# A change to a kernel

A Trainium2 kernel in raw Bass. Each change is traced through the code before it is run; then its result is given, and at the end why.

## The inputs

From the reference program:

~~~python
kernel_name = 'mk_macaron_d1_jaxref_r8_d6fcc6'
~~~

The reference program's inputs, by name, type and shape:

~~~text
L0_attn_x: float32 [32, 256, 128]
L0_attn_Wq: float32 [128, 128]
L0_attn_bq: float32 [128]
L0_attn_Wk: float32 [128, 128]
L0_attn_bk: float32 [128]
L0_attn_Wv: float32 [128, 128]
L0_attn_bv: float32 [128]
L0_attn_Wo: float32 [128, 128]
L0_attn_bo: float32 [128]
L0_attn_phase_modulators: float32 [16, 16]
L0_attn_interference_weights: float32 [16]
L0_ffn_cn_w1: float32 [128, 128]
L0_ffn_cn_b1: float32 [128]
L0_ffn_cn_w2: float32 [128, 64]
L0_ffn_cn_b2: float32 [64]
L0_ffn_cn_w3: float32 [64, 32]
L0_ffn_cn_b3: float32 [32]
L0_ffn_cn_w4: float32 [32, 1]
L0_ffn_cn_b4: float32 [1]
L0_ffn_gc_w1: float32 [128, 64]
L0_ffn_gc_b1: float32 [64]
L0_ffn_gc_w2: float32 [64, 32]
L0_ffn_gc_b2: float32 [32]
L0_ffn_gc_w3: float32 [32, 1]
L0_ffn_gc_b3: float32 [1]
L0_ffn_adaptive_range: float32 [1]
~~~

## The kernel

This version passes the check below. Parts that the changes do not touch are left out, as marked.

~~~python
from contextlib import ExitStack
import numpy as np
import concourse.bass as bass
from concourse import mybir
ALU = mybir.AluOpType
ACT = mybir.ActivationFunctionType
AX = mybir.AxisListType
F32 = mybir.dt.float32
I32 = mybir.dt.int32
U32 = mybir.dt.uint32
P = 128
BATCH, SEQ = 32, 256
TOKENS = BATCH * SEQ
TILES = TOKENS // P
HEADS, HD, WL = 16, 8, 16
GROUPS, HPG = 4, 4
STRIP = 32
QUADS, BPQ = BATCH // 4, 4
QTOK = BPQ * SEQ
BANK = 512
SCALE = 1.0 / np.sqrt(HD)
KERR = 2.7e-18 * 1000000.0
LN_EPS = 1e-5
CYCLES = 3
EXACT_ONE_BOUND = 2.4e-4 / KERR
ROW_NORM2 = 129.0
_WIDTHS = [
# ... lines 28 to 33 left out
_EARLY_WIDTHS = [("wq", P), ("wk", P), ("bq", P), ("bk", P), ("iw", WL), ("pm", HEADS * WL)]
def _columns(widths):
    table, at = {}, 0
    for name, width in widths:
        table[name] = (at, width)
        at += width
    return table, at
COL, PARAM_COLS = _columns(_WIDTHS)
EARLY, EARLY_COLS = _columns(_EARLY_WIDTHS)
GQ, GK, GV, GBV, GKB, GQB = 0, P, 2 * P, 2 * P + STRIP, 2 * P + 2 * STRIP, 2 * P + 2 * STRIP + HPG
GKA = GQB + 1
GCOLS = GKA + 1
def col(params, name, k=0, n=None):
    a, w = COL[name] if name in COL else EARLY[name]
    return params[:, a + k:a + k + (w if n is None else n)]
class Store:
    pass
class Load:
    def __init__(self, nc, ctx, s, x_in, params_in, early_in):
        def sem(name):
            return ctx.enter_context(nc.semaphore(name))
# ... lines 55 to 57 left out
        early = ctx.enter_context(nc.sbuf_tensor("early", [P, EARLY_COLS], F32))
        scratch = ctx.enter_context(nc.sbuf_tensor("guard_scratch", [P, 5 * P], F32))
        angle = ctx.enter_context(nc.sbuf_tensor("guard_angle", [P, 3, HEADS * WL], F32))
        turns = ctx.enter_context(nc.sbuf_tensor("guard_turns", [P, HEADS * WL], I32))
        tops = ctx.enter_context(nc.sbuf_tensor("guard_tops", [P, 4], F32))
        psum = ctx.enter_context(nc.psum_tensor("guard_psum", [P, BANK], F32))
        x_tiles = x_in.rearrange("b (u p) f -> p (b u) f", p=P)
        def sync(sp):
            sp.dma_start(early[:], early_in).then_inc(early_loaded, 16)
            for c in range(s.x_chunks):
                n = TILES // s.x_chunks
                if c == 1:
                    sp.dma_start(s.params[:], params_in).then_inc(params_loaded, 16)
                sp.dma_start(s.x[:, c * n:(c + 1) * n, :], x_tiles[:, c * n:(c + 1) * n, :]).then_inc(s.x_loaded[c], 16)
        def vector(dve):
            nc.vector.memset(scratch[:, 0:P], 1.0).then_inc(ones_set, 1)
# ... lines 74 to 121 left out
        def tensor(pe):
            pe.wait_ge(ones_set, 2)
            pe.wait_ge(squares_ready, 1)
            nc.tensor.matmul(psum[:, 0:2 * P], scratch[:, 0:P], scratch[:, P:3 * P], start=True,
                             stop=True).then_inc(sums_ready, 1)
        def scalar(act):
            act.wait_ge(angle_ready, 1)
            nc.scalar.activation(angle[:, 1, :], angle[:, 0, :], ACT.Sin).then_inc(sine_ready, 1)
            act.wait_ge(sine_ready, 1)
        def vector_late(dve):
            dve.wait_ge(params_loaded, 16)
            ar = col(s.params, "arange")
            nc.vector.tensor_scalar(s.ffn_consts[:, 0:1], ar, 0.3, None, ALU.mult).then_inc(step, 1)
            nc.vector.tensor_scalar(s.ffn_consts[:, 1:2], ar, 0.7, None, ALU.mult).then_inc(step, 1)
            nc.vector.tensor_scalar(s.ffn_consts[:, 2:3], col(s.params, "b4"), 0.5, None, ALU.mult).then_inc(step, 1)
            nc.vector.tensor_scalar(s.ffn_consts[:, 3:4], col(s.params, "gb3"), 0.5, None, ALU.mult).then_inc(step, 1)
            dve.wait_ge(step, 18)
        self.params_loaded = params_loaded
        self.sync, self.vector, self.tensor, self.scalar, self.vector_late = sync, vector, tensor, scalar, vector_late
ST = 16
STEPS = CYCLES * TILES // ST
NORM_GROUPS = TILES // 8
class Norm:
    def __init__(self, nc, ctx, s, tag, psum, bank, keep=None):
        def sem(name):
            return ctx.enter_context(nc.semaphore(f"{name}_{tag}"))
        def sb(name, shape):
            return ctx.enter_context(nc.sbuf_tensor(f"{name}_{tag}", shape, F32))
# ... lines 150 to 163 left out
    def moments_of(self, dve, g):
        nc = self.nc
        if g:
            dve.wait_ge(self.moments_ready, 8 * g)
        for k in range(8):
            nc.vector.bn_stats(self.stats[:, k, :], self.s.x[:, 8 * g + k, :]).then_inc(self.stats_ready, 1)
        for k in range(8):
            dve.wait_ge(self.stats_ready, 8 * g + k + 1)
            nc.vector.bn_aggr(self.moments[:, 8 * g + k, :], self.stats[:, k, :]).then_inc(self.moments_ready, 1)
    def root(self, act, g):
        act.wait_ge(self.moments_ready, 8 * g + 8)
        self.nc.scalar.activation(self.std[:, 8 * g:8 * g + 8], self.moments[:, 8 * g:8 * g + 8, 1], ACT.Sqrt,
                                  bias=self.s.eps[:]).then_inc(self.std_ready, 1)
    def scalars(self, dve, g):
# ... lines 178 to 184 left out
        if self.dve_tiles:
            self.await_scalars(dve, g)
            for k in self.dve_tiles:
                ins = self.nc.vector.tensor_scalar(*self.tile(g, k), ALU.mult, ALU.add)
            ins.then_inc(self.dve_normed, 1)
    def await_scalars(self, eng, g):
        eng.wait_ge(self.scalars_ready, g + 1)
        if g >= self.held:
            eng.wait_ge(self.turned_ready, g - 1)
    def tile(self, g, k):
        t = 8 * g + k
        return (self.normed[:, 8 * (g % self.held) + k, :], self.s.x[:, t, :], self.rstd[:, t:t + 1],
                self.shift[:, t:t + 1])
    def normalise_pool(self, pool, g):
        self.await_scalars(pool, g)
        for k in self.pool_tiles:
            ins = self.nc.gpsimd.tensor_scalar(*self.tile(g, k), ALU.mult, ALU.add)
        ins.then_inc(self.pool_normed, 1)
    def normalise_act(self, act, g):
        self.await_scalars(act, g)
        for k in self.act_tiles:
            dst, rows, rstd, shift = self.tile(g, k)
            ins = self.nc.scalar.activation(dst, rows, ACT.Identity, bias=shift, scale=rstd)
        ins.then_inc(self.act_normed, 1)
    def turn(self, pe, g):
        pe.wait_ge(self.pool_normed, g + 1)
        pe.wait_ge(self.act_normed, g + 1)
        if self.dve_tiles:
            pe.wait_ge(self.dve_normed, g + 1)
        if g >= 2:
            pe.wait_ge(self.ft_ready, g - 1)
        for k in range(8):
            b = self.bank + 2 * (g % 2) + k // 4
            ins = self.nc.tensor.transpose(self.psum[:, b, (k % 4) * P:(k % 4 + 1) * P],
                                           self.normed[:, 8 * (g % self.held) + k, :], col(self.s.params, "ident"))
        ins.then_inc(self.turned_ready, 1)
# ... lines 221 to 233 left out
def norm_phase(nc, s, tag, normed, inputs=None):
    with ExitStack() as ctx:
        psum = ctx.enter_context(nc.psum_tensor(f"ln_psum_{tag}", [P, 4, BANK], F32))
# ... lines 237 to 239 left out
        if load:
            @block.sync
            def _(sp):
                load.sync(sp)
        @block.vector
        def _(dve):
            if load:
                load.vector(dve)
            for g in range(NORM_GROUPS + 1):
                if g < NORM_GROUPS:
                    if load:
                        dve.wait_ge(s.x_loaded[g * s.x_chunks // NORM_GROUPS], 16)
                    norm.moments_of(dve, g)
                if g:
                    norm.scalars(dve, g - 1)
            if load:
                load.vector_late(dve)
        @block.scalar
        def _(act):
            if load:
                load.scalar(act)
            for g in range(NORM_GROUPS + 2):
                if g < NORM_GROUPS:
                    norm.root(act, g)
                if 1 <= g <= NORM_GROUPS:
                    norm.normalise_act(act, g - 1)
                if g >= 2:
                    norm.put(act, g - 2, s.row_sums)
            act.wait_ge(norm.ft_ready, NORM_GROUPS)
        @block.gpsimd
        def _(pool):
            for g in range(NORM_GROUPS):
                norm.normalise_pool(pool, g)
        @block.tensor
        def _(pe):
            if load:
                load.tensor(pe)
                pe.wait_ge(load.params_loaded, 16)
            for g in range(NORM_GROUPS):
                norm.turn(pe, g)
def ffn_phase(nc, s, tag, normed, out):
    with ExitStack() as ctx:
        def sem(name):
            return ctx.enter_context(nc.semaphore(f"{name}_{tag}"))
        def sb(name, shape):
            return ctx.enter_context(nc.sbuf_tensor(f"{name}_{tag}", shape, F32))
# ... lines 286 to 299 left out
        psum = ctx.enter_context(nc.psum_tensor(f"ffn_psum_{tag}", [P, 8, BANK], F32))
# ... lines 301 to 304 left out
        def fresh_tiles(u):
            return bass.ds((u % 2) * ST, ST)
        def h2_of(u, c, n):
            return bass.ds((u % 2) * 2 + c, n)
        def chunk_cols(t, c, n=1):
            return bass.ds((t % 4) * (4 * BANK) + c * BANK, n * BANK)
        def iterations(eng, body, context_layer=None):
            for t in range(4):
                body(t, 0, t, False, t % 2)
                if context_layer is not None and t < 3:
                    context_layer(t)
            for t in range(4, 8):
                body(t, 0, 3, True, t % 2)
            with eng.Fori(4, STEPS // 2) as k:
                for odd in range(2):
                    body(k * 2 + odd, 0, 3, True, odd)
            for t in range(STEPS, STEPS + 3):
                body(t, t - STEPS + 1, 3, False, t % 2)
        @block.tensor
        def _(pe):
            def context_layer(k):
                if k:
                    pe.wait_ge(g_act, k)
                w, rows, hidden = (("gw1", P, s.row_sums), ("gw2", 64, g1), ("gw3", STRIP, g2))[k]
                nc.tensor.matmul(psum[0:(64, STRIP, P)[k], TURN + k % 2, 0:BATCH], col(p, w)[0:rows, :],
                                 hidden[0:rows, :], start=True, stop=True).then_inc(g_mm, 1)
            def turn(t, half, odd):
                if half == 0:
                    pe.wait_ge(rows_ready, t - 3)
                if not isinstance(t, int) or t > 4 or half:
                    pe.wait_ge(ft_ready, (t - 4) * 2 + half)
                for k in range(8):
                    ins = nc.tensor.transpose(psum[:, TURN + k // 4, (k % 4) * P:(k % 4 + 1) * P],
                                              fresh[:, odd * ST + half * 8 + k, :], col(p, "ident"))
                ins.then_inc(turned_ready, 1)
# ... lines 340 to 374 left out
            def layer1(t, half, turns):
                if turns:
                    pe.wait_ge(ft_ready, (t - 4) * 2 + half + 1)
                for c in (2 * half, 2 * half + 1):
                    ins = nc.tensor.matmul(psum[:, L1 + c % 2, :], col(p, "w1"), s.ft[:, chunk_cols(t, c)],
                                           start=True, stop=True)
                ins.then_inc(l1_ready, 1)
# ... lines 382 to 386 left out
        def _(act):
            def context_layer(k):
                act.wait_ge(g_mm, k + 1)
                dst, rows, func, bias, scale = (
                    (g1, 64, ACT.Gelu, col(p, "gb1"), 1.0 / SEQ),
                    (g2, STRIP, ACT.Gelu, col(p, "gb2"), 1.0),
                    (gt, P, ACT.Tanh, s.ffn_consts[:, 3:4], 0.5))[k]
                nc.scalar.activation(dst[0:rows, :], psum[0:rows, TURN + k % 2, 0:BATCH], func, bias=bias[0:rows, :],
                                     scale=scale).then_inc(g_act, 1)
            def put(t, half):
                act.wait_ge(turned_ready, (t - 4) * 2 + half + 1)
                nc.scalar.copy(s.ft[:, chunk_cols(t, 2 * half, 2)],
                               psum[:, TURN:TURN + 2, :].rearrange("p a q -> p (a q)")).then_inc(ft_ready, 1)
            def body(t, lo, hi, turns, odd):
                if hi >= 3:
                    u = t - 3
                    act.wait_ge(l4_ready, u + 1)
                    if not isinstance(t, int) or u >= 4:
                        act.wait_ge(coef_ready, u - 3)
                    nc.scalar.activation(th[:, bass.ds((u % 4) * ST, ST)], psum[:, L4, 0:ST], ACT.Tanh, bias=s.ffn_consts[:, 2:3],
                                         scale=0.5).then_inc(tanh_ready, 1)
                if turns:
                    put(t, 0)
                if lo <= 1 <= hi:
                    act.wait_ge(l2_ready, t)
                    nc.scalar.activation(h2[:, h2_of(t - 1, 0, 2), :], psum[:, L2:L2 + 2, :], ACT.Gelu,
                                         bias=col(p, "b2")).then_inc(h2_ready, 1)
                if turns:
                    put(t, 1)
                if lo <= 0:
                    hidden1(t, 0)
                if lo <= 2 <= hi:
                    act.wait_ge(l3_ready, t - 1)
                    nc.scalar.activation(h3[:], psum[:, L3, :], ACT.Gelu, bias=col(p, "b3")).then_inc(h3_ready, 1)
                if lo <= 0:
                    hidden1(t, 1)
            def hidden1(t, half):
                act.wait_ge(l1_ready, t * 2 + half + 1)
                nc.scalar.activation(h1[:, 2 * half:2 * half + 2, :], psum[:, L1:L1 + 2, :], ACT.Gelu,
                                     bias=col(p, "b1")).then_inc(h1_ready, 1)
            iterations(act, body, context_layer)
            if norm:
                for g in range(NORM_GROUPS + 2):
                    if g < NORM_GROUPS:
                        norm.root(act, g)
                    if 1 <= g <= NORM_GROUPS:
                        norm.normalise_act(act, g - 1)
                    if g >= 2:
                        norm.put(act, g - 2)
                act.wait_ge(norm.ft_ready, NORM_GROUPS)
        @block.gpsimd
        def _(pool):
            with pool.Fori(0, STEPS - 4) as u:
                pool.wait_ge(rows_ready, u + 1)
                nc.gpsimd.tensor_copy(normed[:, bass.ds((u % 4) * ST, ST), :],
                                      fresh[:, fresh_tiles(u), :]).then_inc(rows_kept, 1)
            if norm:
                for g in range(NORM_GROUPS):
                    norm.normalise_pool(pool, g)
        @block.vector
        def _(dve):
# ... lines 448 to 465 left out
            TWIST = ((0, 2, ALU.add), (1, 3, ALU.subtract), (2, 0, ALU.subtract), (3, 1, ALU.add))
            def cycle(u, first):
                product(u, first)
                if not (isinstance(u, int) and u < 2):
                    dve.wait_ge(rows_kept, u - 1)
                    dve.wait_ge(turned_ready, (u - 1) * 2)
                for dst, src, op in TWIST:
                    ins = nc.vector.tensor_tensor(fresh[:, fresh_tiles(u), dst * STRIP:(dst + 1) * STRIP],
                                                  normed[:, bass.ds((u % 4) * ST, ST), dst * STRIP:(dst + 1) * STRIP],
                                                  prod[:, :, src * STRIP:(src + 1) * STRIP], op)
                ins.then_inc(rows_ready, 1)
# ... lines 477 to 486 left out
            def last_cycle(u, k):
                dve.wait_ge(rows_kept, u - 3)
                xs = s.x[:, k * ST:(k + 1) * ST, :]
                product(u, False)
                dve.wait_ge(half_added, k + 1)
                for dst, src, op in TWIST:
                    part = xs[:, :, dst * STRIP:(dst + 1) * STRIP]
                    ins = nc.vector.scalar_tensor_tensor(out=part, in0=prod[:, :, src * STRIP:(src + 1) * STRIP],
                                                         scalar=(0.5 if op == ALU.add else -0.5), in1=part,
                                                         op0=ALU.mult, op1=ALU.add)
                ins.then_inc(x_ready, 1)
# ... lines 498 to 509 left out
        @block.sync
        def _(sp):
            if out is None:
                sp.wait_ge(x_ready, 4)
            else:
                out_tiles = out.rearrange("b (u p) f -> p (b u) f", p=P)
                for k in range(4):
                    sp.wait_ge(x_ready, k + 1)
                    sp.dma_start(out_tiles[:, k * ST:(k + 1) * ST, :], s.x[:, k * ST:(k + 1) * ST, :]).then_inc(stored, 16)
                sp.wait_ge(stored, 16 * 4)
BODIES = QUADS * GROUPS
PAIRS, HPP = 2, 2
PAIR_CELLS = HPP * WL // 2
CELLS = PAIRS * PAIR_CELLS
V1 = HD + 1
OFFLOADED = (6, 14, 18, 26, 30)
PASSES_IN = (
# ... lines 527 to 535 left out
PASS_COUNT = 6
ACT_BODY = 2 * CELLS - len(OFFLOADED)
VEC_SLOT = 4
EXP_TOP = 64 * 2 ** 23
MANTISSA, ONE_BITS, EXPONENT = 0x007FFFFF, 0x3F800000, 0x7F800000
QE, QW, QM, QQ = 37.6797618, 1.54356314, -1.70058876, 14.9355406
def units_through(c):
    return 2 * (c + 1) - sum(1 for at in OFFLOADED if at <= c)
TURNS = [c for c in range(CELLS) for _ in range(1 if c in OFFLOADED else 2)]
assert GROUPS * len(TURNS) % 4 == 0
def slot_of(turn, phase):
    return (phase * len(TURNS) + turn) % 4
def slots_of(c, phase):
    return [slot_of(n, phase) for n, at in enumerate(TURNS) if at == c]
AT = (("st1", (1, 1, 2, 3)), ("k", (4,)), ("q", (5,)), ("turn", (7,)), ("v", (8,)), ("wo", (9,)),
      ("nat", (10, 11, 12, 12, 16, 17, 20, 20)), ("peak", (22,)), ("st0", (24, 24, 28, 28)))
AT_FIRST = (("natx", (0, 0, 1, 1)), ("peakx", (2, 2)), ("st1", (3, 3, 4, 4)), ("k", (5,)), ("q", (6,)), ("v", (8,))) + AT[6:]
def plan_of(first, last):
    plan = [[] for _ in range(CELLS)]
    for kind, cells in AT_FIRST if first else AT:
        for n, c in enumerate(cells):
# ... lines 557 to 568 left out
            elif kind in ("k", "q", "v", "peak") and not last:
                plan[c].append((kind, 0))
    return plan
PROLOGUE = ([("k", 0), ("q", 0)] + [("nat", (0, b)) for b in range(BPQ)] + [("peak", 0)] +
            [("st", (0, b)) for b in range(BPQ)] + [("v", 0)])
BURSTS_FIRST = sum(len(c) for c in plan_of(True, False))
BURSTS = sum(len(c) for c in plan_of(False, False))
assert len(PROLOGUE) % 2 == 0 and BURSTS_FIRST % 2 == 0 and BURSTS % 2 == 0
def place(kind, k, first, last):
    return [x for c in plan_of(first, last) for x in c].index((kind, k))
def bursts_before(i):
    if isinstance(i, int) and i == 0:
        return len(PROLOGUE)
    return (i - 1) * BURSTS + (len(PROLOGUE) + BURSTS_FIRST)
def attention_phase(nc, s):
    with ExitStack() as ctx:
        def sem(name):
            return ctx.enter_context(nc.semaphore(name))
        def sb(name, shape, dt=F32):
            return ctx.enter_context(nc.sbuf_tensor(name, shape, dt))
        staged, work_ready, work_used = sem("staged"), sem("work_ready"), sem("work_used")
        exp_done, vec_exp_done, cell_done = sem("exp_done"), sem("vec_exp_done"), sem("cell_done")
        pass_done, pv_used, v_ready = sem("pass_done"), sem("pv_used"), sem("v_ready")
        zeros_set, sums_ready, fold_step, folded = sem("zeros_set"), sem("z_ready"), sem("fold_step"), sem("folded")
        wo_staged, part_ready = sem("wo_staged"), sem("part_ready")
        rows = sb("rows", [P, QTOK])
        gp = sb("gp", [P, GCOLS])
        wo_now = sb("wo_now", [STRIP + 1, P])
        km = sb("km", [P, BPQ, SEQ])
        qs = sb("qs", [P, BPQ, SEQ])
        v_next = sb("v_next", [P, BPQ, 2, HPG, STRIP])
        v_now = sb("v_now", [P, BPQ, 2, HPG, STRIP])
        peak = sb("peak", [P, BPQ, 2, P])
        st = sb("st", [P, PAIRS, HPP, BPQ, BANK])
        v_const = sb("v_const", [P, BPQ, 2, PAIRS, STRIP])
        ex = sb("ex", [P, VEC_SLOT + 1, BPQ, 2, SEQ])
        bits = sb("bits", [P, BPQ * BANK], U32)
        frac = sb("frac", [P, BPQ * BANK], U32)
        turned = sb("turned", [P, WL // 2, 8, STRIP])
        sums = sb("sums", [P, WL // 2, 8, HPP])
        gain = sb("gain", [P, WL // 2, 8, HPP])
# ... lines 610 to 613 left out
        psum = ctx.enter_context(nc.psum_tensor("att_psum", [P, 8, BANK], F32))
        PV = 4
        block = ctx.enter_context(nc.Block())
        p = s.params
        def body_loop(body):
            for n in range(BODIES):
                body(n, n == 0, n == BODIES - 1, n % GROUPS)
        def taken(eng):
            return eng.If(eng.value_load(s.cos_is_one[0:1, 0:1], min_val=0, max_val=1) == 1)
        def zero(x):
            return isinstance(x, int) and x <= 0
        @block.gpsimd
        def _(pool):
            with taken(pool):
                nc.gpsimd.memset(peak[:], 0.0).then_inc(zeros_set, 1)
                nc.gpsimd.memset(v_next[:], 0.0).then_inc(zeros_set, 1)
                pool.wait_ge(zeros_set, 2)
                nc.gpsimd.memset(att_t[STRIP:STRIP + 1], 1.0 / GROUPS).then_inc(zeros_set, 1)
                pool.wait_ge(zeros_set, 3)
                for j in range(HPG):
                    at = (j % HPP) * V1 + HD
                    nc.gpsimd.memset(v_next[:, :, :, j, at:at + 1], 1.0).then_inc(zeros_set, 1)
        @block.sync
        def _(sp):
            with taken(sp):
                def stage(i, used):
                    if used is not None:
                        sp.wait_ge(work_used, used)
                    sp.dma_start(gp[:], s.groups_in[:, bass.ds((i % GROUPS) * GCOLS, GCOLS)]).then_inc(staged, 16)
                    sp.dma_start(rows[:], s.ft[:, bass.ds((i // GROUPS) * QTOK, QTOK)]).then_inc(staged, 16)
                stage(0, None)
                stage(1, PROLOGUE.index(("v", 0)) + 1)
                stage(2, bursts_before(0) + place("v", 0, True, False) + 1)
                with sp.Fori(1, BODIES - 2) as i:
                    stage(i + 2, bursts_before(i) + (place("v", 0, False, False) + 1))
        @block.scalar
        def _(act):
            with taken(act):
                scale = act.alloc_register("channel_scale")
                nc.scalar.activation(table_call[:], s.eps[:], ACT.Exp)
                def body(i, first, last, phase):
                    for turn, c in enumerate(TURNS):
                        pair, within = c // PAIR_CELLS, c % PAIR_CELLS
                        slot = slot_of(turn, phase)
                        k = sorted(slots_of(c, phase)).index(slot)
                        w = 2 * (within // HPP) + k
                        act.reg_load(scale, s.chan_scale[0:1, bass.ds(
                            phase * (HPG * WL) + (pair * HPP + c % HPP) * WL + w, 1)].bitcast(I32))
                        if turn == 0:
                            act.wait_ge(work_used, PROLOGUE.index(("st", (0, BPQ - 1))) + 1 if first else bursts_before(i))
                        elif within == 0 and TURNS[turn - 1] != c:
                            act.wait_ge(work_used, bursts_before(i) + (place("st", (1, BPQ - 1), first, last) + 1))
                        read = TURNS[turn - 4]
                        if turn >= 4:
                            act.wait_ge(cell_done, i * CELLS + (read + 1))
                        elif not first:
                            act.wait_ge(cell_done, (i - 1) * CELLS + (read + 1))
                        nc.scalar.activation(ex[:, slot].rearrange("p b k q -> p (b k q)"),
                                             st[:, pair, c % HPP].rearrange("p b q -> p (b q)"), ACT.Exp,
                                             scale=scale).then_inc(exp_done, 1)
                body_loop(body)
        @block.tensor
        def _(pe):
            with taken(pe):
                def burst(kind, k, n, slot, i, first, last):
                    if not isinstance(n, int) or n >= 2:
                        pe.wait_ge(work_used, n - 1)
                    n0 = bursts_before(i) if not zero(i + 1) else 0
                    def at(kind, k):
                        return PROLOGUE.index((kind, k)) if zero(i + 1) else place(kind, k, first, last)
                    if kind in ("k", "q"):
                        if kind == "k":
# ... lines 686 to 695 left out
                    elif kind in ("nat", "natx"):
                        h, b = k
                        if k == (0, 0):
                            pe.wait_ge(work_used, n0 + (at("q", 0) + 1))
                        for qc in range(2):
                            for jj in range(HPP):
# ... lines 702 to 705 left out
                    elif kind == "peak":
                        pe.wait_ge(work_used, n)
                        for t in range(8):
                            ins = nc.tensor.transpose(psum[:, slot + t // 4, (t % 4) * P:(t % 4 + 1) * P],
                                                      peak[:, t // 2, t % 2, :], col(p, "ident"))
                    elif kind == "peakx":
                        if k == 0:
                            pe.wait_ge(work_used, n)
                        for t in range(4):
                            ins = nc.tensor.transpose(psum[:, slot, t * P:(t + 1) * P], peak[:, 2 * k + t // 2, t % 2, :],
                                                      col(p, "ident"))
                    elif kind == "st":
                        h, b = k
                        if k == (0, 0) or (first and k == (1, 0)):
                            pe.wait_ge(work_used, n)
                        for kc in range(2):
                            for jj in range(HPP):
                                strip = slice((h * HPP + jj) * STRIP, (h * HPP + jj + 1) * STRIP)
                                ins = nc.tensor.matmul(psum[:, slot + jj, kc * SEQ:(kc + 1) * SEQ],
                                                       km[strip, b, kc * P:(kc + 1) * P], qs[strip, b, :],
                                                       start=(kc == 0), stop=(kc == 1), skip_group_check=True)
                    elif kind == "turn":
                        pe.wait_ge(folded, i * 4)
# ... lines 729 to 731 left out
                    elif kind == "wo":
                        pe.wait_ge(work_used, n if last else n0 + (at("turn", 0) + 1))
                        pe.wait_ge(wo_staged, i)
                        for t in range(8):
                            ins = nc.tensor.matmul(psum[:, slot + t // 4, (t % 4) * P:(t % 4 + 1) * P],
                                                   att_t[:, t // 2, (t % 2) * P:(t % 2 + 1) * P], wo_now[:],
                                                   start=(t % 4 == 0), stop=(t % 4 == 3), skip_group_check=True)
                    ins.then_inc(work_ready, 1)
                def pv(i, c, phase):
                    h, jj, within = c // PAIR_CELLS, c % HPP, c % PAIR_CELLS
                    pe.wait_ge(exp_done, i * ACT_BODY + units_through(c))
                    slots = sorted(slots_of(c, phase))
                    if c in OFFLOADED:
                        order = OFFLOADED.index(c)
                        pe.wait_ge(vec_exp_done, i * len(OFFLOADED) + (order + 1))
                        slots.append(VEC_SLOT)
                    group = i * WL + c // HPP
                    if jj == 0 and not (isinstance(i, int) and group < 4):
                        pe.wait_ge(pv_used, group - 3)
                    if within == 0:
                        pe.wait_ge(v_ready, (i * PAIRS + h) * 2 + 2)
                    bank = PV + (c // HPP) % 4
                    for kc in range(2):
                        for b in range(BPQ):
                            ins = nc.tensor.matmul(psum[STRIP * b:STRIP * (b + 1), bank, :],
                                                   v_now[:, b, kc, h * HPP + jj, :],
                                                   ex[:, slots[0]:slots[1] + 1:slots[1] - slots[0], b, kc, :],
                                                   start=(jj == 0 and kc == 0), stop=(jj == 1 and kc == 1))
                    if c in OFFLOADED:
                        power = (bits, frac)[order % 2][:].bitcast(F32).rearrange("p (b k q) -> p b k q", b=BPQ, k=2)
                        for kc in range(2):
                            for b in range(BPQ):
                                ins = nc.tensor.matmul(psum[STRIP * b:STRIP * (b + 1), bank, SEQ:2 * SEQ],
                                                       v_const[:, b, kc, h, :], power[:, b, kc, :],
                                                       start=False, stop=False, skip_group_check=True)
                    ins.then_inc(cell_done, 1)
                for n, (kind, k) in enumerate(PROLOGUE):
                    burst(kind, k, n, 2 * (n % 2), -1, False, False)
                def body(i, first, last, phase):
                    n0, u = bursts_before(i), 0
                    for c, bursts in enumerate(plan_of(first, last)):
                        for kind, k in bursts:
                            burst(kind, k, n0 + u, 2 * (u % 2), i, first, last)
                            u += 1
                        pv(i, c, phase)
                body_loop(body)
                n0 = bursts_before(BODIES - 1) + 6
                for u, kind in enumerate(("turn", "wo")):
                    burst(kind, 0, n0 + u, 2 * (u % 2), BODIES, False, True)
        @block.vector
        def _(dve):
            with taken(dve):
                def evacuate(kind, k, n, slot, i, first, last):
                    dve.wait_ge(work_ready, n + 1)
                    banks = psum[:, slot:slot + 2, :]
                    n0 = bursts_before(i) if not zero(i + 1) else 0
                    def at(kind, k):
                        return PROLOGUE.index((kind, k)) if zero(i + 1) else place(kind, k, first, last)
                    if kind == "k":
                        dve.wait_ge(staged, (i + 1) * 32 + 32)
                        ins = nc.vector.tensor_scalar(km[:].rearrange("p b q -> p (b q)"),
                                                      banks.rearrange("p a q -> p (a q)"), gp[:, GKA:GKA + 1], None, ALU.add)
                    elif kind == "q":
                        ins = nc.vector.tensor_scalar(qs[:].rearrange("p b q -> p (b q)"),
                                                      banks.rearrange("p a q -> p (a q)"), gp[:, GQB:GQB + 1], None, ALU.add)
                    elif kind == "v":
                        src = psum[:, slot, 0:2 * P].rearrange("p (t h j d) -> p t h j d", t=8, h=PAIRS, j=HPP)
                        bias = gp[:, GBV:GBV + STRIP].rearrange("p (o h j d) -> p o h j d", o=1, h=PAIRS, j=HPP)
                        to = v_next[:].rearrange("p b k (h j) s -> p (b k) h j s", j=HPP)
                        for jj in range(HPP):
                            ins = nc.vector.tensor_tensor(to[:, :, :, jj, jj * V1:jj * V1 + HD], src[:, :, :, jj, :],
                                                          bias[:, :, :, jj, :].to_broadcast([P, 8, PAIRS, HD]), ALU.add)
                    elif kind in ("nat", "natx"):
                        h, b = k
                        to = peak[:, b].rearrange("p c (j s) -> p j c s", s=STRIP)[:, h * HPP:(h + 1) * HPP, :, 0]
                        ins = nc.vector.tensor_reduce(to, banks.rearrange("p j (c q) -> p j c q", c=2), AX.X, ALU.max,
                                                      negate=True)
                    elif kind == "peak":
                        dve.wait_ge(work_used, n0 + (at("q", 0) + 1))
                        strips = slice(0, P // 2 if zero(i + 1) else P)
                        all_q = qs[strips].rearrange("p b q -> p (b q)")
                        ins = nc.vector.tensor_tensor(all_q, all_q, psum[strips, slot:slot + 2, :].rearrange("p a q -> p (a q)"),
                                                      ALU.add)
                    elif kind == "peakx":
                        dve.wait_ge(work_used, PROLOGUE.index(("q", 0)) + 1)
                        some_q = qs[P // 2:P, 2 * k:2 * k + 2].rearrange("p b q -> p (b q)")
                        ins = nc.vector.tensor_tensor(some_q, some_q, psum[P // 2:P, slot, :], ALU.add)
                    elif kind == "st":
                        h, b = k
                        if b == 0 and h == 1 and not first:
                            dve.wait_ge(exp_done, i * ACT_BODY)
                        if b == 0 and h == 0 and not zero(i + 1):
                            dve.wait_ge(exp_done, i * ACT_BODY + units_through(PAIR_CELLS - 1))
                        ins = nc.vector.tensor_copy(st[:, h, :, b, :], banks)
                    elif kind == "turn":
# ... lines 827 to 829 left out
                    elif kind == "wo":
                        cols = s.x[:, bass.ds(((i - 1) // GROUPS) * (2 * BPQ), 2 * BPQ), :].rearrange("p t f -> p (t f)")
                        dve.wait_ge(work_used, n - 2)
                        ins = nc.vector.tensor_tensor(cols, cols, banks.rearrange("p a q -> p (a q)"), ALU.add)
                    ins.then_inc(work_used, 1)
                def exp_pass(name, i, order):
                    c = OFFLOADED[order]
                    unit = i * len(OFFLOADED) + order
                    n, h = unit * (PASS_COUNT - 1), c // PAIR_CELLS
                    whole, part_of = (bits, frac) if order % 2 == 0 else (frac, bits)
                    e = ex[:, VEC_SLOT].rearrange("p b k q -> p (b k q)")
# ... lines 841 to 843 left out
                    if name == "I":
                        dve.wait_ge(work_used, bursts_before(i) + (BPQ if h else 0))
                        if not fresh:
                            dve.wait_ge(vec_exp_done, unit)
                            if order == 0 and len(OFFLOADED) % 2 == 1:
                                dve.wait_ge(cell_done, before)
                        w = 2 * ((c % PAIR_CELLS) // HPP) + 1
                        factor = s.chan_bits[:, bass.ds((i % GROUPS) * (HPG * WL) + (h * HPP + c % HPP) * WL + w, 1)]
                        nc.vector.tensor_scalar(whole[:], st[:, h, c % HPP].rearrange("p b q -> p (b q)"), factor,
                                                float(EXP_TOP), ALU.mult, ALU.add).then_inc(pass_done, 1)
                    elif name == "M":
                        dve.wait_ge(pass_done, n + 1)
                        if not fresh:
                            dve.wait_ge(cell_done, before)
                        nc.vector.tensor_scalar(part_of[:], whole[:], MANTISSA, ONE_BITS, ALU.bitwise_and,
                                                ALU.bitwise_or).then_inc(pass_done, 1)
# ... lines 860 to 876 left out
                def transpose_out(i, g):
                    group = i * WL + g
                    dve.wait_ge(cell_done, group * HPP + HPP)
                    if g % 4 == 0 and not zero(group):
                        dve.wait_ge(folded, i * 4 + g // 4)
# ... lines 882 to 893 left out
                def weight(i, half):
                    h = i * 4 + half
                    n = i * 16 + half * 4
                    dve.wait_ge(fold_step, n + 1)
                    nc.vector.tensor_tensor(both, both, gain[:].rearrange("p w c (j o) -> p (w c) j o", o=1)
                                            .to_broadcast([P, 64, HPP, HD]), ALU.mult).then_inc(fold_step, 1)
                def tree(i, half):
# ... lines 901 to 906 left out
                    dve.wait_ge(fold_step, n + 4)
                    to = att[:, :, (half // 2) * 16:(half // 2) * 16 + 16].rearrange("p c (j d) -> p c j d", d=HD)
                    pair = both[:, 0:8], both[:, 8:16]
                    if half % 2 == 0:
                        nc.vector.tensor_tensor(to, *pair, ALU.add).then_inc(folded, 1)
                    else:
                        nc.vector.tensor_tensor(part[:], *pair, ALU.add).then_inc(part_ready, 1)
                        dve.wait_ge(part_ready, i * 2 + (half + 1) // 2)
                        dve.wait_ge(folded, h)
                        nc.vector.tensor_tensor(to, to, part[:], ALU.add).then_inc(folded, 1)
                def stage_wo(i):
                    nc.vector.tensor_copy(wo_now[:], p[0:STRIP + 1, bass.ds(COL["wo"][0] + ((i - 1) % GROUPS) * P, P)]
                                          ).then_inc(wo_staged, 1)
                def stage_v(h, used):
                    dve.wait_ge(work_used, used)
                    nc.vector.tensor_copy(v_now[:, :, :, h * HPP:(h + 1) * HPP, :].rearrange("p b k j s -> p (b k) (j s)"),
                                          v_next[:, :, :, h * HPP:(h + 1) * HPP, :].rearrange("p b k j s -> p (b k) (j s)")
                                          ).then_inc(v_ready, 1)
                    nc.vector.tensor_scalar(v_const[:, :, :, h, :].rearrange("p b k s -> p (b k) s"),
                                            v_next[:, :, :, h * HPP, :].rearrange("p b k s -> p (b k) s"), QE, None,
                                            ALU.mult).then_inc(v_ready, 1)
                for n, (kind, k) in enumerate(PROLOGUE):
                    if (kind, k) == ("nat", (0, 0)):
                        dve.wait_ge(zeros_set, 1)
                    if (kind, k) == ("v", 0):
                        dve.wait_ge(zeros_set, 3 + HPG)
                    evacuate(kind, k, n, 2 * (n % 2), -1, False, False)
                for h in range(PAIRS):
                    stage_v(h, PROLOGUE.index(("v", 0)) + 1)
                def body(i, first, last, phase):
                    n0, u = bursts_before(i), 0
                    for c, bursts in enumerate(plan_of(first, last)):
                        for kind, k in bursts:
# ... lines 940 to 943 left out
                        if c == 6 and not first:
                            dve.wait_ge(cell_done, i * CELLS)
                            stage_v(1, bursts_before(i))
                        if c == 31 and not last:
                            dve.wait_ge(cell_done, i * CELLS + PAIR_CELLS)
                            stage_v(0, n0 + (place("v", 0, first, last) + 1))
                        if c == 3 and not first:
                            weight(i - 1, 3)
# ... lines 952 to 970 left out
                for u, kind in enumerate(("turn", "wo")):
                    evacuate(kind, 0, n0 + u, 2 * (u % 2), BODIES, False, True)
                dve.wait_ge(work_used, n0 + 2)
def attention_general_phase(nc, s):
    with ExitStack() as ctx:
        def sem(name):
            return ctx.enter_context(nc.semaphore(name))
        def sb(name, shape, dt=F32):
            return ctx.enter_context(nc.sbuf_tensor(name, shape, dt))
# ... lines 980 to 996 left out
        psum = ctx.enter_context(nc.psum_tensor("g_psum", [P, 8, BANK], F32))
        KQ, V, QK, PT, OUT, AT, RES = 0, 1, 2, 3, 4, 5, 7
        block = ctx.enter_context(nc.Block())
        p = s.params
        def loops(eng, head, channel, head_end, batch_end):
            flag = eng.value_load(s.cos_is_one[0:1, 0:1], min_val=0, max_val=1)
            with eng.If(flag == 0):
                with eng.Fori(0, BATCH) as b:
                    with eng.Fori(0, HEADS) as h:
                        n = b * HEADS + h
                        head(b, h, n)
                        with eng.Fori(0, WL) as w:
                            channel(h, w, b * (HEADS * WL) + h * WL + w)
                        head_end(b, h, n)
                    batch_end(b)
        def nothing(*_):
            pass
        @block.sync
        def _(sp):
            with sp.If(sp.value_load(s.cos_is_one[0:1, 0:1], min_val=0, max_val=1) == 0):
                sp.dma_start(all_groups[:], s.groups_in).then_inc(g_loaded, 16)
        @block.vector
        def _(dve):
            def done():
                nc.vector.drain()
            def head(b, h, n):
                dve.wait_ge(g_loaded, 16)
                nc.vector.tensor_copy(gp[:], all_groups[:, bass.ds((h // HPG) * GCOLS, GCOLS)]).then_inc(g_staged, 1)
                nc.vector.tensor_copy(rows[:], s.ft[:, bass.ds(b * SEQ, SEQ)]).then_inc(g_staged, 1)
                done()
# ... lines 1027 to 1039 left out
            def channel(h, w, r):
# ... lines 1041 to 1064 left out
                done()
                nc.vector.tensor_reduce(negmax[:], x[:], AX.X, ALU.max, negate=True).then_inc(g_shifted, 1)
                dve.wait_ge(g_exps, r * 2 + 2)
                nc.vector.reciprocal(gain[:, 0, :], total[:])
# ... lines 1069 to 1075 left out
            def head_end(b, h, n):
                dve.wait_ge(g_turned, n + 1)
                nc.vector.tensor_copy(probs[:], psum[:, PT, :].rearrange("p (a q) -> p a q", a=2)).then_inc(g_probs, 1)
                dve.wait_ge(g_heads_out, n + 1)
                nc.vector.tensor_copy(att[:, :, bass.ds(h * HD, HD)],
                                      psum[:, OUT, 0:2 * HD].rearrange("p (a d) -> p a d", a=2)).then_inc(g_head_in, 1)
            def batch_end(b):
                dve.wait_ge(g_att_turned, b + 1)
                for a in range(2):
                    nc.vector.tensor_copy(att_t[:, a], psum[0:STRIP, AT + a, :].rearrange("p (g q) -> p g q", g=GROUPS)
                                          ).then_inc(g_att_in, 1)
                cols = s.x[:, bass.ds(b * 2, 2), :]
                nc.vector.tensor_tensor(cols, cols, col(p, "bo").rearrange("p (o f) -> p o f", o=1)
                                        .to_broadcast([P, 2, P]), ALU.add)
                done()
                dve.wait_ge(g_result, b + 1)
                nc.vector.tensor_tensor(cols, cols, psum[:, RES, 0:2 * P].rearrange("p (a f) -> p a f", a=2),
                                        ALU.add).then_inc(g_added, 1)
            loops(dve, head, channel, head_end, batch_end)
        @block.scalar
        def _(act):
            def channel(h, w, r):
                act.wait_ge(g_angles, r + 1)
                nc.scalar.activation(sine[:], angle[:], ACT.Sin).then_inc(g_sines, 1)
                act.wait_ge(g_shifted, r + 1)
                for a in range(2):
                    nc.scalar.activation(e[:, a, :], x[:, a, :], ACT.Exp, bias=negmax[:, a:a + 1],
                                         accum_out=total[:, a:a + 1]).then_inc(g_exps, 1)
            loops(act, nothing, channel, nothing, nothing)
        @block.tensor
        def _(pe):
            def head(b, h, n):
                pe.wait_ge(g_staged, n * 2 + 2)
                nc.tensor.matmul(psum[:, KQ, 0:SEQ], gp[:, GK:GK + P], rows[:], start=True, stop=False,
                                 skip_group_check=True)
                nc.tensor.matmul(psum[:, KQ, SEQ:2 * SEQ], gp[:, GQ:GQ + P], rows[:], start=False, stop=True,
                                 skip_group_check=True)
                for k in range(2):
                    ins = nc.tensor.matmul(psum[:, V, k * STRIP:(k + 1) * STRIP], rows[:, k * P:(k + 1) * P],
                                           gp[:, GV:GV + STRIP], start=(k == 0), stop=(k == 1), skip_group_check=True)
                ins.then_inc(g_projected, 1)
                pe.wait_ge(g_operands, n * 3 + 3)
                for a in range(2):
                    ins = nc.tensor.matmul(psum[:, QK, a * SEQ:(a + 1) * SEQ], qs[:, a * P:(a + 1) * P], km[:],
                                           start=(a == 0), stop=(a == 1), skip_group_check=True)
                ins.then_inc(g_scores, 1)
            def head_end(b, h, n):
                pe.wait_ge(g_mixed, n * (2 * WL) + 2 * WL)
                for a in range(2):
                    for k in range(2):
                        ins = nc.tensor.transpose(psum[:, PT, k * SEQ + a * P:k * SEQ + (a + 1) * P],
                                                  mix[:, a, k * P:(k + 1) * P], col(p, "ident"))
                ins.then_inc(g_turned, 1)
                pe.wait_ge(g_probs, n + 1)
                for a in range(2):
                    for k in range(2):
                        ins = nc.tensor.matmul(psum[:, OUT, a * HD:(a + 1) * HD], probs[:, k, a * P:(a + 1) * P],
                                               v[:, k, :], start=(a == 0 and k == 0), stop=(k == 1), skip_group_check=True)
                ins.then_inc(g_heads_out, 1)
            def batch_end(b):
                pe.wait_ge(g_head_in, b * HEADS + HEADS)
                for a in range(2):
                    for g in range(GROUPS):
                        ins = nc.tensor.transpose(psum[0:STRIP, AT + a, g * P:(g + 1) * P],
                                                  att[:, a, g * STRIP:(g + 1) * STRIP], col(p, "ident"))
                ins.then_inc(g_att_turned, 1)
                pe.wait_ge(g_att_in, b * 2 + 2)
                for a in range(2):
                    for g in range(GROUPS):
                        ins = nc.tensor.matmul(psum[:, RES, a * P:(a + 1) * P], att_t[:, a, g, :],
                                               col(p, "wo", g * P, P)[0:STRIP, :], start=(a == 0 and g == 0),
                                               stop=(g == GROUPS - 1), skip_group_check=True)
                ins.then_inc(g_result, 1)
                pe.wait_ge(g_added, b + 1)
            loops(pe, head, nothing, head_end, batch_end)
def build(nc, x_in, params_in, early_in, groups_in, out):
    with ExitStack() as ctx:
        def sb(name, shape, dt=F32):
            return ctx.enter_context(nc.sbuf_tensor(name, shape, dt))
        s = Store()
        s.x_chunks = 8
        s.x_loaded = [ctx.enter_context(nc.semaphore(f"x_loaded_{c}")) for c in range(s.x_chunks)]
# ... lines 1158 to 1168 left out
        with nc.sbuf_tensor("normed_a", [P, TILES, P], F32) as normed:
# ... lines 1170 to 1173 left out
        with nc.sbuf_tensor("normed_c", [P, TILES, P], F32) as normed:
            norm_phase(nc, s, "c", normed)
            ffn_phase(nc, s, "c", normed, out)
def strip_columns(w):
    w = np.asarray(w)
    out = np.zeros(w.shape[:-1] + (GROUPS, HPG, STRIP), w.dtype)
    out[..., 1:1 + HD] = w.reshape(w.shape[:-1] + (GROUPS, HPG, HD))
    return out.reshape(w.shape[:-1] + (GROUPS, P))
def lay_out(d):
    f = np.float32
    par, early = np.zeros((P, PARAM_COLS), f), np.zeros((P, EARLY_COLS), f)
    def put(name, value, rows=P):
        array, a = (par, COL[name][0]) if name in COL else (early, EARLY[name][0])
        array[:rows, a:a + value.shape[-1]] = value
# ... lines 1188 to 1217 left out
    par[STRIP, COL["wo"][0]:COL["wo"][0] + GROUPS * P] = np.tile(d["bo"], GROUPS)
# ... lines 1219 to 1231 left out
def kernel(**inputs):
# ... lines 1233 to 1240 left out
    for name, a in (("x", np.ascontiguousarray(d["x"])), ("params", par), ("early", early), ("groups", grp)):
        arrays[f"in_{name}_dram"] = a
        args.append(nc.dram_tensor(f"in_{name}_dram", a.shape, mybir.dt.from_np(a.dtype), kind="ExternalInput").ap())
    args.append(nc.dram_tensor("out_dram", (BATCH, SEQ, P), F32, kind="ExternalOutput").ap())
# ... lines 1245 to 1248 left out
~~~

## The check

Each version is built for the chip and then run in the instruction-level simulator with its race detector on. The run must end, and the outputs must be finite and agree with the reference within bounds. A version can fail by a data race, a semaphore race, a deadlock, NaN or inf, wrong values, a read of memory that it has not written, or a refusal by the build. The simulator fills memory that was never written with NaN and refuses most reads of bytes that still belong to an earlier tile.

## Change 1, to the kernel above

~~~diff
--- before.py
+++ after.py
@@ -590,7 +590,7 @@
         exp_done, vec_exp_done, cell_done = sem("exp_done"), sem("vec_exp_done"), sem("cell_done")
         pass_done, pv_used, v_ready = sem("pass_done"), sem("pv_used"), sem("v_ready")
         zeros_set, sums_ready, fold_step, folded = sem("zeros_set"), sem("z_ready"), sem("fold_step"), sem("folded")
-        wo_staged, part_ready = sem("wo_staged"), sem("part_ready")
+        wo_staged, part_ready, v_moved = sem("wo_staged"), sem("part_ready"), sem("v_moved")
         rows = sb("rows", [P, QTOK])
         gp = sb("gp", [P, GCOLS])
         wo_now = sb("wo_now", [STRIP + 1, P])
@@ -641,11 +641,29 @@
                         sp.wait_ge(work_used, used)
                     sp.dma_start(gp[:], s.groups_in[:, bass.ds((i % GROUPS) * GCOLS, GCOLS)]).then_inc(staged, 16)
                     sp.dma_start(rows[:], s.ft[:, bass.ds((i // GROUPS) * QTOK, QTOK)]).then_inc(staged, 16)
+                def move_v(h, used):
+                    sp.wait_ge(work_used, used)
+                    sp.dma_start(v_now[:, :, :, h * HPP:(h + 1) * HPP, :].rearrange("p b k j s -> p (b k) (j s)"),
+                                 v_next[:, :, :, h * HPP:(h + 1) * HPP, :].rearrange("p b k j s -> p (b k) (j s)")
+                                 ).then_inc(v_moved, 16)
+                def next_v(i):
+                    return bursts_before(i) + place("v", 0, i == 0, False) + 1
                 stage(0, None)
+                sp.wait_ge(zeros_set, 3 + HPG)
+                for h in range(PAIRS):
+                    move_v(h, PROLOGUE.index(("v", 0)) + 1)
                 stage(1, PROLOGUE.index(("v", 0)) + 1)
-                stage(2, bursts_before(0) + place("v", 0, True, False) + 1)
-                with sp.Fori(1, BODIES - 2) as i:
-                    stage(i + 2, bursts_before(i) + (place("v", 0, False, False) + 1))
+                for i in range(BODIES - 1):
+                    if i:
+                        sp.wait_ge(cell_done, i * CELLS)
+                        move_v(1, bursts_before(i))
+                    if i + 2 < BODIES:
+                        stage(i + 2, next_v(i))
+                    sp.wait_ge(cell_done, i * CELLS + PAIR_CELLS)
+                    move_v(0, next_v(i))
+                sp.wait_ge(cell_done, (BODIES - 1) * CELLS)
+                move_v(1, bursts_before(BODIES - 1))
+                sp.wait_ge(v_moved, BODIES * PAIRS * 16)
         @block.scalar
         def _(act):
             with taken(act):
@@ -749,7 +767,8 @@
                     if jj == 0 and not (isinstance(i, int) and group < 4):
                         pe.wait_ge(pv_used, group - 3)
                     if within == 0:
-                        pe.wait_ge(v_ready, (i * PAIRS + h) * 2 + 2)
+                        pe.wait_ge(v_ready, i * PAIRS + h + 1)
+                        pe.wait_ge(v_moved, (i * PAIRS + h + 1) * 16)
                     bank = PV + (c // HPP) % 4
                     for kc in range(2):
                         for b in range(BPQ):
@@ -795,6 +814,8 @@
                         ins = nc.vector.tensor_scalar(qs[:].rearrange("p b q -> p (b q)"),
                                                       banks.rearrange("p a q -> p (a q)"), gp[:, GQB:GQB + 1], None, ALU.add)
                     elif kind == "v":
+                        if not zero(i + 1):
+                            dve.wait_ge(v_moved, (i + 1) * PAIRS * 16)
                         src = psum[:, slot, 0:2 * P].rearrange("p (t h j d) -> p t h j d", t=8, h=PAIRS, j=HPP)
                         bias = gp[:, GBV:GBV + STRIP].rearrange("p (o h j d) -> p o h j d", o=1, h=PAIRS, j=HPP)
                         to = v_next[:].rearrange("p b k (h j) s -> p (b k) h j s", j=HPP)
@@ -919,9 +940,6 @@
                                           ).then_inc(wo_staged, 1)
                 def stage_v(h, used):
                     dve.wait_ge(work_used, used)
-                    nc.vector.tensor_copy(v_now[:, :, :, h * HPP:(h + 1) * HPP, :].rearrange("p b k j s -> p (b k) (j s)"),
-                                          v_next[:, :, :, h * HPP:(h + 1) * HPP, :].rearrange("p b k j s -> p (b k) (j s)")
-                                          ).then_inc(v_ready, 1)
                     nc.vector.tensor_scalar(v_const[:, :, :, h, :].rearrange("p b k s -> p (b k) s"),
                                             v_next[:, :, :, h * HPP, :].rearrange("p b k s -> p (b k) s"), QE, None,
                                             ALU.mult).then_inc(v_ready, 1)
~~~

### Trace

1. The hunks in order:
   - `sem("v_moved")` adds one semaphore.
   - The sync block gains `move_v` (a DMA `v_next` -> `v_now`, +16 on `v_moved`) and `next_v`. The `Fori` of `stage` calls becomes a Python loop that interleaves the moves, ending with a wait of 1024.
   - `pv` waits `v_ready >= i*2+h+1` and `v_moved >= (i*2+h+1)*16`.
   - The evacuation of "v" in a body waits `v_moved >= (i+1)*32`.
   - `stage_v` loses its copy to `v_now` and one `v_ready` increment.

2. Legality of the DMA. Both sides are SBUF and F32, [128, 8, 64] in view, with the partitions alone in dim 0. For h=0 the `(j s)` run covers strips 0 and 1, for h=1 strips 2 and 3, contiguous in each. No dtype change and no transpose, so an SP DMA is allowed. No new tensor is allocated, so space does not move.

3. First contents of `v_next`. Pool increments `zeros_set` by 1+1+1+4 = 7, and SP waits `3 + HPG` = 7. The "v" evacuation of the prologue is signalled through `work_used`, and `move_v` waits `PROLOGUE.index(("v", 0)) + 1`. That entry is the last: 2 + 4 + 1 + 4 gives index 11, so the wait is 12. Both the memsets and the evacuation are complete before the first read.

4. Number of moves. The prologue has 2; the loop i=0..30 gives 31 of h=0 and 30 of h=1 (i=1..30); the tail gives 1. That is 64 moves, or 1024. The last wait is 32*2*16 = 1024, and PE at i=31, h=1 also waits 1024. The totals agree.

5. `v_ready` after the removal. `stage_v` now increments once per half: prologue h=0 and h=1 give 2, body 0 at c=31 gives 3, body 1 at c=6 gives 4. PE wants 1, 2, 3, 4 at (0,0), (0,1), (1,0), (1,1). These match, and `v_const` is covered by them.

6. Overwriting `v_now` while PE reads it. Before body i, `move_v(1)` waits `cell_done >= i*32`, so all cells of body i-1 are done. The move of h=0 for body i+1 waits `i*32+16`, the end of pair 0 in body i. Each half has been consumed before it is replaced. At the tail, i=31 waits 992. Closed by those waits.

7. Overwriting `v_next` while a DMA reads it. The body-i evacuation waits `(i+1)*32`. For i=0 it is 32, both prologue moves; for i=1 it is 64, four moves. Each of these is the full sum of everything issued by then, because the next move of h=0 waits `next_v(i)`, which this evacuation itself raises. The read is therefore protected at the full count.

8. Possible deadlock. In body 1, the "v" evacuation at cell 8 needs 64. This needs `move_v(1)` of i=1, whose conditions are `cell_done >= 32` and `work_used >= bursts_before(1)`, both met without cell 8 of body 1. The SP order before it is `move_v(0)` for body 1, which needs `cell_done >= 16` and the "v" burst of body 0. `stage(2)` before that needs the same burst. `stage(1)` comes after the prologue moves, and neither prologue move waits for anything in body 0. For the last body, `move_v(1)` needs 992. No circle appears in the printed lines.

9. Staging. `stage(i+2)` still waits the "v" burst of body i, the same threshold as before: i=0 gives the first-plan place, i=1..29 the other plan. With `if i + 2 < BODIES` the last staged body is 31. The staged count is unchanged. Putting the loop in Python only unrolls it.

10. Does each `v_moved` wait name a unique set of increments? In the prologue the loop issues
   - `move_v(0, 12)`: wait `work_used >= 12`, DMA, +16
   - `move_v(1, 12)`: the same wait, already met, DMA, +16

   Nothing between them waits for the first DMA. PE at body 0, cell 0 executes `pe.wait_ge(v_moved, 16)`, meaning the h=0 half. Both DMAs can be in flight then. The DMA page of the Trainium skill says each of the up to 16 engines posts its own +1, completion is not FIFO per issuing engine, and two DMAs in flight sharing one semaphore can satisfy a wait before the first has landed. For example 10 increments of h=0 and 6 of h=1 reach 16.

11. Could another PE wait cover it? At cell 0 PE also waits `exp_done`, whose producer reads `st`, and `v_ready >= 1`, whose producer is the DVE multiply into `v_const`. Neither producer waits on `v_moved`. The DVE wait of 32 belongs to the "v" evacuation in body 0, at cell 8, and PE's cell 0 does not depend on it. The suspicion stands: the wait of 16 does not identify the first DMA.

12. A middle trip, i=1. Before it SP issues `move_v(0)` (total 48) after `cell_done >= 16` and body 0's "v", then waits `cell_done >= 32` and `work_used >= bursts_before(1)` and issues `move_v(1)` (total 64). PE at body 1, cell 0 waits 48. Neither SP wait depends on the earlier move finishing, since PE's cells 16..31 of body 0 need only 32. So 48 can be met by 32 plus a mixture of both moves. In time the earlier move has had 16 cells to finish, but no semaphore states it. Body 31 repeats this with threshold 1008. By contrast PE's h=1 waits, 32, 64, ..., 1024, count both halves, and any next move of h=0 is issued only after the evacuation of step 7 has waited for the same total.

13. Contrast with `staged`: it also carries two DMAs, but the printed wait is `(i + 1) * 32 + 32`, the total of both. The `x_loaded` chunks each have their own semaphore. The odd multiples of 16 on `v_moved` are a new kind of wait here.

14. Weighing. Counts, overwrites and progress close. What remains is the shared completion semaphore with intermediate thresholds, present from body 0 on every schedule, since SP issues the two moves back to back. The consequent early read of `v_now` is the same fault seen as data, and the wait itself is met first. The forecast is a semaphore race on `v_moved`, at PE's wait for 16. Some doubt remains over whether the detector treats DMAs from one queue as ordered.

Verdict before the run: it fails with a semaphore race (chance of passing: 17 in 100).

### Result

The version failed with a semaphore race.

~~~text
SemaphoreRace: PE (I-8195) waits for semaphore $171 v_moved >= 16, which can be met by SP (I-2080) (incremented it to 16) and also by SP (I-2082) (incremented it to 32): on hardware the wait may pass after either.
~~~

## Trying a fix

Steps 10 and 11 found this: SP (I-2080) and SP (I-2082) are the prologue moves of h=0 and h=1, and PE's wait is `v_moved >= 16`. Step 12's waits for 48 to 1008 share the slip. A semaphore per half makes every wait a full total.

~~~diff
--- before.py
+++ after.py
@@ -591,5 +591,6 @@
         pass_done, pv_used, v_ready = sem("pass_done"), sem("pv_used"), sem("v_ready")
         zeros_set, sums_ready, fold_step, folded = sem("zeros_set"), sem("z_ready"), sem("fold_step"), sem("folded")
-        wo_staged, part_ready, v_moved = sem("wo_staged"), sem("part_ready"), sem("v_moved")
+        wo_staged, part_ready = sem("wo_staged"), sem("part_ready")
+        v_moved = [sem(f"v_moved_{h}") for h in range(PAIRS)]
         rows = sb("rows", [P, QTOK])
         gp = sb("gp", [P, GCOLS])
@@ -646,5 +647,5 @@
                     sp.dma_start(v_now[:, :, :, h * HPP:(h + 1) * HPP, :].rearrange("p b k j s -> p (b k) (j s)"),
                                  v_next[:, :, :, h * HPP:(h + 1) * HPP, :].rearrange("p b k j s -> p (b k) (j s)")
-                                 ).then_inc(v_moved, 16)
+                                 ).then_inc(v_moved[h], 16)
                 def next_v(i):
                     return bursts_before(i) + place("v", 0, i == 0, False) + 1
@@ -664,5 +665,6 @@
                 sp.wait_ge(cell_done, (BODIES - 1) * CELLS)
                 move_v(1, bursts_before(BODIES - 1))
-                sp.wait_ge(v_moved, BODIES * PAIRS * 16)
+                for h in range(PAIRS):
+                    sp.wait_ge(v_moved[h], BODIES * 16)
         @block.scalar
         def _(act):
@@ -769,5 +771,5 @@
                     if within == 0:
                         pe.wait_ge(v_ready, i * PAIRS + h + 1)
-                        pe.wait_ge(v_moved, (i * PAIRS + h + 1) * 16)
+                        pe.wait_ge(v_moved[h], (i + 1) * 16)
                     bank = PV + (c // HPP) % 4
                     for kc in range(2):
@@ -816,5 +818,6 @@
                     elif kind == "v":
                         if not zero(i + 1):
-                            dve.wait_ge(v_moved, (i + 1) * PAIRS * 16)
+                            for h in range(PAIRS):
+                                dve.wait_ge(v_moved[h], (i + 1) * 16)
                         src = psum[:, slot, 0:2 * P].rearrange("p (t h j d) -> p t h j d", t=8, h=PAIRS, j=HPP)
                         bias = gp[:, GBV:GBV + STRIP].rearrange("p (o h j d) -> p o h j d", o=1, h=PAIRS, j=HPP)
~~~

Each half gets 32 moves, so both totals are 512. The next move of a half waits for `cell_done` counts that PE raises after its own wait, and for `work_used` counts that DVE raises after its waits, so no uncounted increment can come early. One more semaphore is allocated, and no wait for progress is added. The remaining risk is a fault in left-out lines or in the moves themselves that the first message hid. Chance of passing: 88 in 100.

The patched version passed the check.

The run confirms that one semaphore per half removes the reported race and that no second fault shows in the simulator; the patched version was not run on a chip. The patch cures the fault: the same 64 moves run, and PE's wait names the half it reads. It gives up no overlap and no part of the change, only one more semaphore. The hunks were tested together, so none is proven alone.

## Why change 1 failed

The rule that decides it is in the DMA page of the Trainium skill: up to 16 engines finish independently, completion is not FIFO per issuing engine, and a wait for one DMA can be met by increments of another in flight on the same semaphore. Sharing is sound where the wait counts both, as with `staged`. Before the change, DVE's `tensor_copy` filled `v_now` and raised `v_ready` in DVE's own order, so a count named its half. By the skill page a chip would be harmed too: PE could read stale or unwritten `v_now` (not run).

The trace in hindsight. The forecast before the run was right. Steps 10 and 11 decided it, and they hold. The recount agrees with step 4: 2 + 31 + 30 + 1 = 64 moves, 1024 in total. Step 8 placed "v" at cell 8 from `AT` and `AT_FIRST`, with `plan_of` partly left out. Step 14's doubt, whether the detector takes DMAs of one queue as ordered, is settled for these increments: it does not. The mixtures of step 12 were not reached by the failing run; the patched version removes them as well.

To carry over. When several DMAs count on one semaphore, check for each wait whether a later DMA can be in flight before the awaited one has landed. A threshold below the total already issued does not name a particular DMA, unless the awaited one had landed before the later ones were issued.
